# A change to a kernel

A Trainium2 kernel in Tile for eight cores. Each change is traced through the code before it is run; then its result is given, and at the end why.

## The inputs

From the reference program:

~~~python
kernel_name = 'mk_xattn_ffn_d1_seqx_r8_f5a9f1'
~~~

The reference program's inputs, by name, type and shape, before any split over the cores:

~~~text
x: bfloat16 [16, 256, 128]
ctx_1024: bfloat16 [16, 64, 128]
L0_xattn_Wk: bfloat16 [128, 128]
L0_xattn_Wv: bfloat16 [128, 128]
L0_xattn_bv: bfloat16 [128]
L0_xattn_Wq: bfloat16 [128, 128]
L0_xattn_bq: bfloat16 [128]
L0_xattn_Wo: bfloat16 [128, 128]
L0_xattn_bo: bfloat16 [128]
L0_ffn_Wr: bfloat16 [128, 8]
L0_ffn_br: bfloat16 [8]
L0_ffn_W1: bfloat16 [8, 128, 512]
L0_ffn_b1: bfloat16 [8, 512]
L0_ffn_g1: bfloat16 [8, 512]
L0_ffn_be1: bfloat16 [8, 512]
L0_ffn_W2: bfloat16 [8, 512, 128]
L0_ffn_b2: bfloat16 [8, 128]
L0_ffn_g2: bfloat16 [8, 128]
L0_ffn_be2: bfloat16 [8, 128]
~~~

## The kernel

This version passes the check below.

~~~python
import ml_dtypes
import numpy as np
from concourse import mybir
from concourse.libnrt import (
    PhysicalAddress,
    get_dma_mask_from_physical,
    logical_to_physical_core_id,
)
BF = mybir.dt.bfloat16
F16 = mybir.dt.float16
F32 = mybir.dt.float32
U32 = mybir.dt.uint32
AF = mybir.ActivationFunctionType
ALU = mybir.AluOpType
AX = mybir.AxisListType
ET = mybir.EngineType
EPS = 1e-5
CHIP = ("core_a", "core_b", "hbm")
def input_shard_spec():
    return {"x": (CHIP, None, None), "ctx_1024": (CHIP, None, None)}
def _route(arm, src_rank, dst_rank):
    base = arm.logical - arm.logical % 8
    s = logical_to_physical_core_id(base + src_rank, arm.node_id_4, trn_type="TRN2")
    d = logical_to_physical_core_id(base + dst_rank, arm.node_id_4, trn_type="TRN2")
    return PhysicalAddress.from_phys(d, node_id=arm.node_id_4), get_dma_mask_from_physical(s, d)
def kernel(tc, ins, outs):
    nc = tc.nc
    pe, act, dve, pool, sp = nc.tensor, nc.scalar, nc.vector, nc.gpsimd, nc.sync
    W = {k: ins["L0_ffn_" + k] for k in ("Wr", "br", "W1", "b1", "g1", "be1", "W2", "b2", "g2", "be2")}
    A = {k: ins["L0_xattn_" + k] for k in ("Wk", "Wv", "bv", "Wq", "bq", "Wo", "bo")}
    blob = np.zeros((128, 128 * 3 + 12 + 512), np.float32)
    eye = np.eye(128, dtype=np.float32)
    blob[:, 0:128] = eye
    blob[:, 128:256] = eye
    blob[127, 128:256] = -1.0
    blob[:, 255] = 0.0
    blob[0, 256 + 127] = 1.0
    for j in range(4):
        blob[j, 384 + j] = 1.0
        blob[j, 388 + j] = -1.0
        blob[4 + j, 388 + j] = 1.0
        blob[j, 396 + 128 * j:524 + 128 * j] = 1.0
    cdram = nc.inline_tensor(blob.astype(ml_dtypes.bfloat16), name="consts_bf")
    sb_cm = tc.sbuf_pool(name="sb", bufs=1)
    wk_cm = tc.sbuf_pool(name="wk", bufs=2)
    ps_cm = tc.psum_pool(name="ps", bufs=1)
    with sb_cm as sb, wk_cm as wk, ps_cm as ps:
        def T(shape, dt, name):
            return sb.tile(shape, dt, name=name)
        def PS(tag, shape, dt, name):
            return ps.tile(shape, dt, name=name, tag=tag, bufs={"z": 3, "h": 2, "a": 1, "s": 1, "m": 1}[tag])
        C = T([128, 908], BF, "C")
        IB = C[:, 0:128]
        X = T([128, 2, 2, 128], BF, "X")
        CTX = T([128, 128], BF, "CTX")
        WK, WQ, WV, WO = (T([128, 128], BF, n) for n in ("WK", "WQ", "WV", "WO"))
        W1 = T([128, 8, 512], BF, "W1")
        W2 = T([128, 8, 4, 128], BF, "W2")
        W1p = T([128, 8, 512], BF, "W1p")
        W2p = T([128, 8, 4, 128], BF, "W2p")
        GBR = T([16, 512], BF, "GBR")
        BQ = T([128, 2], BF, "BQ")
        BO = T([1, 128], BF, "BO")
        BR = T([1, 8], BF, "BR")
        WR = T([128, 8], BF, "WR")
        G2R = T([8, 128], BF, "G2R")
        FR = T([128, 2, 128], BF, "FR")
        B2R = T([8, 2, 128], BF, "B2R")
        ones = T([128, 128], BF, "ones")
        dve.memset(ones[:], 1.0)
        junk = T([128, 512], BF, "junk")
        dve.memset(junk[:], 0.0)
        IH = T([128, 128], F16, "IH")
        sp.dma_start(out=X[:], in_=ins["x"][:, :, :].rearrange("b (p a) d -> p b a d", a=2))
        act.dma_start(out=WQ[:], in_=A["Wq"][:, :])
        sp.dma_start(out=C[:, 0:396], in_=cdram[:, 0:396])
        act.dma_start(out=WK[:], in_=A["Wk"][:, :])
        act.preload_act_table_set("natural_log_exp_and_others")
        sp.dma_start(out=CTX[:], in_=ins["ctx_1024"][:, :, :].rearrange("b c d -> (b c) d"))
        sp.dma_start(out=WO[:], in_=A["Wo"][:, :])
        sp.dma_start(out=WV[:], in_=A["Wv"][:, :])
        pool.dma_start(out=BQ[:, 0:1], in_=A["bq"][:].rearrange("(p o) -> p o", o=1))
        pool.dma_start(out=BO[:], in_=A["bo"][:].rearrange("(o p) -> o p", o=1))
        pool.dma_start(out=BQ[:, 1:2], in_=A["bv"][:].rearrange("(p o) -> p o", o=1))
        pool.dma_start(out=GBR[0:8, :], in_=W["g1"][:, :])
        pool.dma_start(out=GBR[8:16, :], in_=W["be1"][:, :])
        pool.dma_start(out=W1p[127:128, :, :], in_=W["b1"][:, :].rearrange("(o e) f -> o e f", o=1))
        for e in range(0, 8, 2):
            sp.dma_start(out=W1[:, e:e + 2, :], in_=W["W1"][e:e + 2, :, :].rearrange("e d f -> d e f"))
            if e == 2:
                sp.dma_start(out=W2[:, 0:2], in_=W["W2"][0:2, :, :].rearrange("e (f c) d -> f e c d", c=4))
        for e in range(2, 8, 2):
            sp.dma_start(out=W2[:, e:e + 2], in_=W["W2"][e:e + 2, :, :].rearrange("e (f c) d -> f e c d", c=4))
        pool.dma_start(out=WR[:], in_=W["Wr"][:, :])
        pool.dma_start(out=BR[:], in_=W["br"][:].rearrange("(o p) -> o p", o=1))
        pool.memset(B2R[:], 0.0)
        pool.dma_start(out=C[:, 396:908], in_=cdram[:, 396:908])
        pool.memset(FR[:], 0.0)
        pool.dma_start(out=B2R[4:8], in_=W["b2"][:, :].rearrange("(g j) d -> j g d", g=2))
        pool.dma_start(out=G2R[:], in_=W["g2"][:, :])
        pool.dma_start(out=FR[4:8], in_=W["g2"][:, :].rearrange("(g j) d -> j g d", g=2))
        pool.dma_start(out=FR[8:12], in_=W["be2"][:, :].rearrange("(g j) d -> j g d", g=2))
        iota = T([128, 8], F32, "iota")
        pool.iota(iota[:], pattern=[[1, 8]], base=0, channel_multiplier=0, allow_small_or_imprecise_dtypes=True)
        eps1 = T([128, 1], F32, "eps1")
        dve.memset(eps1[:], EPS)
        xaT = T([128, 2, 256], F16, "xaT")
        dve.memset(xaT[:], 1.0)
        xnT = T([128, 4, 128], F16, "xnT")
        dve.memset(xnT[:], 1.0)
        VO = T([128, 2, 2, 128], F16, "VO")
        dve.memset(VO[:], 0.0)
        O512 = T([128, 32], BF, "O512")
        dve.memset(O512[:], 1.0 / 512)
        O128 = T([128, 32], BF, "O128")
        dve.memset(O128[:], 1.0 / 128)
        ONEH = T([1, 128], F16, "ONEH")
        dve.memset(ONEH[:], 1.0)
        jp = PS("z", [128, 512], F32, "jp")
        def warm(n, w=512, jp=jp):
            for _ in range(n):
                pe.matmul(jp[:, 0:w], lhsT=junk[:, 0:128], rhs=junk[:, 0:w], start=True, stop=True)
        XA = T([128, 4, 128], F16, "XA")
        XN = T([128, 4, 128], F16, "XN")
        st1 = T([128, 4, 6], F32, "st1")
        mv1 = T([128, 4, 2], F32, "mv1")
        lv1 = T([128, 4], F32, "lv1")
        rs1 = T([128, 4], F32, "rs1")
        P = T([128, 2, 2, 64], F16, "P")
        psm = T([128, 4], F32, "psm")
        nmx = T([128, 4], F32, "nmx")
        rinv = T([128, 4], F32, "rinv")
        PT = T([128, 2, 128], F16, "PT")
        X2 = T([128, 4, 128], F32, "X2")
        st2 = T([128, 4, 6], F32, "st2")
        mv2 = T([128, 4, 2], F32, "mv2")
        lv2s = T([128, 4], F32, "lv2s")
        rs2 = T([128, 4], F32, "rs2")
        def bn(b, src, st):
            for a in range(2):
                dve.bn_stats(st[:, 2 * b + a, :], src(2 * b + a))
        def ag(b, st, mv):
            for i in (2 * b, 2 * b + 1):
                dve.bn_aggr(mv[:, i, :], st[:, i, :])
        def rstd(b, mv, lv, rs):
            r = slice(2 * b, 2 * b + 2)
            act.activation(lv[:, r], mv[:, r, 1], AF.Ln, bias=eps1[:, 0:1])
            act.activation(rs[:, r], lv[:, r], AF.Exp, scale=-0.5)
        def norm(b, out, src, mv, rs):
            for i in (2 * b, 2 * b + 1):
                dve.tensor_scalar(out[:, i, :], src(i), mv[:, i, 0:1], rs[:, i:i + 1], op0=ALU.subtract, op1=ALU.mult)
        def turn(b, src, dst, tag="h"):
            tp = PS(tag, [128, 2, 128], F16, "tp")
            for a in range(2):
                pe.transpose(tp[:, a, :], src[:, 2 * b + a, :], IH[:])
            return lambda: act.copy(dst, tp[0:127, :, :])
        xs = lambda i: X[:, i // 2, i % 2, :]
        x2s = lambda i: X2[:, i, :]
        W1P = {}
        def prep_w1(e, tag="z"):
            w1_p = PS(tag, [128, 512], F32, "w1_p")
            pe.matmul(w1_p[:], lhsT=C[:, 128:256], rhs=W1[:, e, :], start=True, stop=True)
            return lambda eng=act.copy: eng(W1p[0:127, e, :], w1_p[0:127, :])
        GB = T([128, 8, 4, 2], BF, "GB")
        def prep_gb():
            gb_p = PS("m", [128, 4, 16], BF, "gb_p")
            for c in range(4):
                pe.transpose(gb_p[:, c, :], GBR[:, c::4], IB[0:16, 0:16])
            dve.tensor_copy(GB[:].rearrange("p e c s -> p c s e"), gb_p[:].rearrange("p c (s e) -> p c s e", s=2))
        def prep_w2(e):
            pool.tensor_tensor(W2p[:, e], W2[:, e], GB[:, e, :, 0:1].broadcast_to([128, 4, 128]), op=ALU.mult)
        CDB = T([128, 2, 4, 128], BF, "CDB")
        MSP = [T([128, 2, 128], BF, f"MSP{k}") for k in range(2)]
        MK = T([8, 4], F32, "MK")
        CDRP = {}
        CDc = T([128, 2, 2, 4], BF, "CDc")
        def rows_a(g):
            cd_p = PS("a", [128, 4, 2], F32, "cd_p")
            for j in range(4):
                for c in range(4):
                    pe.matmul(cd_p[:, j, :], lhsT=W2[:, 4 * g + j, c, :], rhs=GB[:, 4 * g + j, c, :], start=c == 0, stop=c == 3)
            act.copy(CDc[:, g].rearrange("p s j -> p j s"), cd_p[:])
        def rows_c():
            CDRP[0] = PS("a", [8, 2, 128], BF, "cdr_p")
            for g in range(2):
                pe.transpose(CDRP[0][:, g, :], CDc[:, g].rearrange("p s j -> p (s j)"), IB)
        CDR = T([8, 2, 128], BF, "CDR")
        def rows_d():
            dve.tensor_tensor(CDR[:], CDRP[0][:], B2R[:], op=ALU.add)
        def rows_e(j):
            dve.tensor_scalar(CDB[0:8, :, j, :], CDR[:], MK[:, j:j + 1], None, op0=ALU.mult)
        G2T = T([128, 8], F32, "G2T")
        DG = T([128, 8, 128], BF, "DG")
        def prep_g2t():
            g2_p = PS("s", [128, 8], BF, "g2_p")
            pe.transpose(g2_p[:], G2R[:], IB[0:8, 0:8])
            dve.tensor_copy(G2T[:], g2_p[:])
        def prep_dg(e):
            pool.tensor_scalar(DG[:, e, :], IB, G2T[:, e:e + 1], None, op0=ALU.mult)
        WRp = T([128, 8], F16, "WRp")
        def prep_wr():
            wr_p = PS("s", [128, 8], F32, "wr_p")
            pe.matmul(wr_p[:], lhsT=C[:, 128:256], rhs=WR[:], start=True, stop=False)
            pe.matmul(wr_p[:], lhsT=C[0:1, 256:384], rhs=BR[0:1, :], start=False, stop=True)
            dve.tensor_copy(WRp[:], wr_p[:])
        LG = T([128, 4, 8], F32, "LG")
        mx8 = T([128, 4, 8], F32, "mx8")
        ix8 = T([128, 4, 8], U32, "ix8")
        ixf = T([128, 4, 2], F32, "ixf")
        dl = T([128, 4], F32, "dl")
        ex = T([128, 4], F32, "ex")
        gk = T([128, 4, 2], F32, "gk")
        exq = T([128, 4], F32, "exq")
        geq = T([128, 4, 2, 8], F32, "geq")
        gate = T([128, 4, 8], F32, "gate")
        CM = T([128, 2, 2, 2, 128], BF, "CM")
        gte = T([128, 4, 2, 8], F32, "gte")
        def router(part):
            if part == 0:
                lg_p = PS("m", [128, 4, 8], F32, "lg_p")
                for i in range(4):
                    pe.matmul(lg_p[:, i, :], lhsT=xnT[:, i, :], rhs=WRp[:], start=True, stop=True)
                dve.tensor_copy(LG[:], lg_p[:])
            elif part == 1:
                for i in range(4):
                    dve.max(mx8[:, i, :], LG[:, i, :])
                for i in range(4):
                    dve.max_index(ix8[:, i, :], mx8[:, i, :], LG[:, i, :])
                dve.tensor_tensor(dl[:], mx8[:, :, 1], mx8[:, :, 0], op=ALU.subtract)
                dve.tensor_copy(ixf[:], ix8[:, :, 0:2])
            elif part == 2:
                act.activation(ex[:], dl[:], AF.Exp)
                dve.tensor_tensor(geq[:], iota[:].rearrange("p (a k e) -> p a k e", a=1, k=1).broadcast_to([128, 4, 2, 8]), ixf[:].rearrange("p a (k e) -> p a k e", e=1).broadcast_to([128, 4, 2, 8]), op=ALU.is_equal)
                dve.tensor_scalar(exq[:], ex[:], 1.0, None, op0=ALU.add)
            elif part == 3:
                dve.reciprocal(gk[:, :, 0], exq[:])
            elif part == 4:
                dve.tensor_tensor(gk[:, :, 1], gk[:, :, 0], ex[:], op=ALU.mult)
            elif part == 5:
                dve.tensor_tensor(gte[:], geq[:], gk[:].rearrange("p a (k e) -> p a k e", e=1).broadcast_to([128, 4, 2, 8]), op=ALU.mult)
            elif part == 6:
                dve.tensor_tensor(gate[:], gte[:, :, 0, :], gte[:, :, 1, :], op=ALU.add)
            else:
                for g in range(2):
                    dve.tensor_copy(CM[:, :, g, :, 8:12], gate[:, :, 4 * g:4 * g + 4].rearrange("p (b a) e -> p b a e", b=2))
        OUT = [T([128, 2, 128], BF, f"OUT{b}") for b in range(2)]
        RCV = [T([128, 7, 256], BF, f"RCV{b}") for b in range(2)]
        H, HQ, Z, ST, ACC, WW, WWQ, VEE, R1, R2, S2, MSB, PR, GC = ({} for _ in range(14))
        def mm1(i, hc):
            b, e = i // 8, i % 8
            xr = xnT[:, 2 * b:2 * b + 2, :].rearrange("p a t -> p (a t)")
            if hc == 0:
                H[i] = wk.tile([128, 4, 256], BF, name="H", bufs=4)
                HQ[i] = wk.tile([128, 4, 256], BF, name="HQ", bufs=4)
            hp = PS("h", [128, 2, 256], F32, "hp")
            for k in range(2):
                pe.matmul(hp[:, k, :], lhsT=W1p[:, e, 2 * hc + k::4], rhs=xr, start=True, stop=True)
            act.activation(H[i][:, 2 * hc:2 * hc + 2, :], hp[:], AF.Relu)
        def sq(i, hc):
            hs = slice(2 * hc, 2 * hc + 2)
            eng = pool if hc == 0 and 3 <= i < 15 else dve
            eng.tensor_tensor(HQ[i][:, hs, :], H[i][:, hs, :], H[i][:, hs, :], op=ALU.mult)
        HS, HQS = {}, {}
        def pair(i):
            HS[i] = wk.tile([128, 2, 256], BF, name="HS", bufs=3)
            dve.tensor_tensor(HS[i][:], H[i][:, 0:2, :], H[i][:, 2:4, :], op=ALU.add)
        def pairq(i):
            HQS[i] = wk.tile([128, 2, 256], BF, name="HQS", bufs=3)
            dve.tensor_tensor(HQS[i][:], HQ[i][:, 0:2, :], HQ[i][:, 2:4, :], op=ALU.add)
        def mm2(i):
            g, j, e = i // 4, i % 4, i % 8
            if j % 2 == 0:
                Z[g, j // 2] = PS("z", [128, 2, 256], F32, "zt")
            z = Z[g, j // 2]
            for c in range(4):
                pe.matmul(z[:, j % 2, :], lhsT=W2p[:, e, c, :], rhs=H[i][:, c, :], start=c == 0 and j % 2 == 0, stop=False)
        def stat(i):
            g, j = i // 4, i % 4
            if j == 0:
                ST[g] = PS("s", [128, 2, 2, 4, 32], F32, "st")
            n = 4 if i == 15 else 2
            for s, src in ((0, H[i] if i == 15 else HS[i]), (1, HQ[i] if i == 15 else HQS[i])):
                for t in range(2):
                    for c in range(n):
                        pe.matmul(ST[g][:, t, s, j, :], lhsT=src[:, c, 128 * t:128 * t + 128], rhs=O512[:], start=c == 0, stop=c == n - 1)
        def s1a(g):
            st = ST[g][:, :, :, :, 0]
            MSB[g] = MSP[g % 2]
            msq = wk.tile([128, 2, 4], F32, name="msq")
            ve = wk.tile([128, 2, 4], F32, name="ve")
            lv = wk.tile([128, 2, 4], F32, name="lv")
            VEE[g] = wk.tile([128, 2, 4], F32, name="vee")
            m = wk.tile([128, 2, 4], F32, name="m")
            dve.tensor_copy(m[:], st[:, :, 0, :])
            dve.tensor_tensor(msq[:], m[:], m[:], op=ALU.mult)
            dve.scalar_tensor_tensor(ve[:], st[:, :, 1, :], EPS, msq[:], op0=ALU.add, op1=ALU.subtract)
            dve.tensor_scalar(ve[:], ve[:], EPS, None, op0=ALU.max)
            S1[g] = m, ve, lv
        S1 = {}
        def s1c(g):
            m, ve, lv = S1[g]
            act.activation(lv[:], ve[:], AF.Ln)
            act.activation(MSB[g][:, :, 4:8], lv[:], AF.Exp, scale=0.5)
            dve.tensor_copy(MSB[g][:, :, 0:4], m[:])
            dve.tensor_scalar(VEE[g][:], ve[:], EPS, None, op0=ALU.mult)
        def s1b(g):
            r1_p = PS("m", [128, 2, 128], BF, "r1_p")
            for t in range(2):
                pe.transpose(r1_p[:, t, :], MSB[g][:, t, :], IB)
            R1[g] = wk.tile([128, 256], BF, name="R1")
            dve.tensor_copy(R1[g][:], r1_p[:].rearrange("p t d -> p (t d)"))
        def s2u(g, k):
            for j in (2 * k, 2 * k + 1):
                pe.matmul(Z[g, k][:, j % 2, :], lhsT=CDB[:, g % 2, j, :], rhs=R1[g][:], start=False, stop=j % 2 == 1)
        def s2a(g, k, e1=act, e2=dve):
            if k == 0:
                WW[g] = wk.tile([128, 4, 256], BF, name="WW")
                WWQ[g] = wk.tile([128, 4, 256], BF, name="WWQ")
            ks = slice(2 * k, 2 * k + 2)
            if e1 is act:
                act.activation(WW[g][:, ks, :], Z[g, k][:], AF.Relu)
            else:
                dve.tensor_scalar(WW[g][:, ks, :], Z[g, k][:], 0.0, None, op0=ALU.max)
            if e2 is act:
                act.activation(WWQ[g][:, ks, :], WW[g][:, ks, :], AF.Square)
            else:
                e2.tensor_tensor(WWQ[g][:, ks, :], WW[g][:, ks, :], WW[g][:, ks, :], op=ALU.mult)
        def s2b(g):
            S2[g] = PS("m", [128, 2, 2, 4, 32], F32, "s2")
            for j in range(4):
                for s, src in ((0, WW[g]), (1, WWQ[g])):
                    for t in range(2):
                        pe.matmul(S2[g][:, t, s, j, :], lhsT=src[:, j, 128 * t:128 * t + 128], rhs=O128[:], start=True, stop=True)
        LV2, MU2 = {}, {}
        def s2c(g):
            s2 = S2[g][:, :, :, :, 0]
            msq2 = wk.tile([128, 2, 4], F32, name="msq2")
            v2 = wk.tile([128, 2, 4], F32, name="v2")
            LV2[g] = wk.tile([128, 2, 4], F32, name="lv2")
            MU2[g] = wk.tile([128, 2, 4], F32, name="mu2")
            dve.tensor_copy(MU2[g][:], s2[:, :, 0, :])
            dve.tensor_tensor(msq2[:], MU2[g][:], MU2[g][:], op=ALU.mult)
            dve.tensor_tensor(v2[:], s2[:, :, 1, :], msq2[:], op=ALU.subtract)
            dve.scalar_tensor_tensor(v2[:], v2[:], 0.0, VEE[g][:], op0=ALU.max, op1=ALU.add)
            V2[g] = v2
        V2 = {}
        CMF = {g: T([128, 2, 4], F32, f"CMF{g}") for g in (2, 3)}
        def s2l(g):
            act.activation(LV2[g][:], V2[g][:], AF.Ln)
            act.activation(LV2[g][:], LV2[g][:], AF.Exp, scale=-0.5)
        def s2d(g):
            b, gg = g // 2, g % 2
            cm = CM[:, b, gg]
            gsl = gate[:, 2 * b:2 * b + 2, 4 * gg:4 * gg + 4]
            if g >= 2:
                dve.tensor_tensor(CMF[g][:], LV2[g][:], gsl, op=ALU.mult)
                dve.scalar_tensor_tensor(cm[:, :, 4:8], CMF[g][:], -1.0, MU2[g][:], op0=ALU.mult, op1=ALU.mult)
                return
            dve.tensor_tensor(cm[:, :, 0:4], LV2[g][:], gsl, op=ALU.mult)
            dve.scalar_tensor_tensor(cm[:, :, 4:8], cm[:, :, 0:4], -1.0, MU2[g][:], op0=ALU.mult, op1=ALU.mult)
        def s2e(g):
            r2_p = PS("m", [128, 2, 128], BF, "r2_p")
            for t in range(2):
                pe.transpose(r2_p[:, t, :], CM[:, g // 2, g % 2, t, :], IB)
            R2[g] = wk.tile([128, 256], BF, name="R2")
            dve.tensor_copy(R2[g][:], r2_p[:].rearrange("p t d -> p (t d)"))
        BCF = {}
        def s2f(g):
            BCF[g] = wk.tile([128, 4, 256], BF, name="BCF")
            row = tc.dram_tile([4, 256], BF, name=f"row{g}")
            sp.dma_start(out=row[:, :], in_=R2[g][0:4, :])
            sp.dma_start(out=BCF[g][:], in_=row[:, :].rearrange("(o j) t -> o j t", o=1).broadcast_to([128, 4, 256]))
        def s3d(g, k, eng=dve):
            if k == 0:
                PR[g] = wk.tile([128, 4, 256], BF, name="PR")
            ks = slice(2 * k, 2 * k + 2)
            eng.tensor_tensor(PR[g][:, ks, :], BCF[g][:, ks, :], WW[g][:, ks, :], op=ALU.mult)
        def s3b(g, k):
            gg, b = g % 2, g // 2
            if k == 0:
                if gg == 0:
                    ACC[b] = PS("a", [128, 2, 128], F32, "acc")
                for t in range(2):
                    pe.matmul(ACC[b][:, t, :], lhsT=R2[g][:, 128 * t:128 * t + 128], rhs=FR[:, gg, :], start=gg == 0 and t == 0, stop=False)
            for t in range(2):
                for j in (2 * k, 2 * k + 1):
                    pe.matmul(ACC[b][:, t, :], lhsT=PR[g][:, j, 128 * t:128 * t + 128], rhs=DG[:, 4 * gg + j, :], start=False, stop=gg == 1 and j == 3 and t == 1)
            if gg == 1 and k == 1:
                dve.tensor_tensor(OUT[b][:], ACC[b][:], X2[:, 2 * b:2 * b + 2, :], op=ALU.add)
        Y = {}
        def scaled_a(g, u):
            for j in range(4):
                for t in range(2):
                    pe.matmul(u[t][:, j, :], lhsT=WW[g][:, j, 128 * t:128 * t + 128], rhs=DG[:, 4 * (g % 2) + j, :], start=True, stop=True)
            Y[g] = T([128, 2, 4, 128], BF, f"Y{g}")
            return u
        def scaled_b(g, u):
            dve.tensor_tensor(Y[g][:, 0], u[0][:], CMF[g][:, 0, :].rearrange("p (j d) -> p j d", d=1).broadcast_to([128, 4, 128]), op=ALU.mult)
            for j in range(4):
                act.mul(Y[g][:, 1, j, :], u[1][:, j, :], CMF[g][:, 1, j:j + 1])
        def fold(g):
            if g == 2:
                ACC[1] = PS("a", [128, 2, 128], F32, "acc")
            for t in range(2):
                pe.matmul(ACC[1][:, t, :], lhsT=R2[g][:, 128 * t:128 * t + 128], rhs=FR[:, g % 2, :], start=g == 2 and t == 0, stop=False)
        def scaled_c(g):
            for j in range(4):
                for t in range(2):
                    pe.matmul(ACC[1][:, t, :], lhsT=IB, rhs=Y[g][:, t, j, :], start=False, stop=g == 3 and j == 3 and t == 1)
        def nmax(b, t_p):
            dve.tensor_reduce(nmx[:, 2 * b:2 * b + 2], t_p[:], axis=AX.X, op=ALU.max, negate=True)
        def expo(b, t_p):
            for a in range(2):
                i = 2 * b + a
                act.activation(P[:, b, a, :], t_p[:, a, :], AF.Exp, bias=nmx[:, i:i + 1], accum_out=psm[:, i:i + 1])
        def scores(b, tag):
            t_p = PS(tag, [128, 2, 64], F32, "t_p")
            for a in range(2):
                pe.matmul(t_p[:, a, :], lhsT=xaT[:, b, 128 * a:128 * a + 128], rhs=MQ[:, 64 * b:64 * b + 64], start=True, stop=True)
            return t_p
        def ptrans(b, tag="h"):
            pt_p = PS(tag, [128, 128], F16, "pt_p")
            pe.transpose(pt_p[:], P[:, b].rearrange("p a k -> p (a k)"), IH[:])
            dve.tensor_copy(PT[:, b, :], pt_p[:])
            dve.reciprocal(rinv[:, 2 * b:2 * b + 2], psm[:, 2 * b:2 * b + 2])
        def attend(b, tag="s"):
            o_p = PS(tag, [128, 2, 128], F32, "o_p")
            pe.matmul(o_p[:], lhsT=PT[:, b, :], rhs=VO[:, b], start=True, stop=True)
            for a in range(2):
                i = 2 * b + a
                dve.scalar_tensor_tensor(X2[:, i, :], o_p[:, a, :], rinv[:, i:i + 1], X[:, b, a, :], op0=ALU.mult, op1=ALU.add)
        with tc.manual_schedule(engines={ET.PE, ET.Activation, ET.DVE, ET.Pool}):
            warm(6)
            bn(0, xs, st1)
            ag(0, st1, mv1)
            rstd(0, mv1, lv1, rs1)
            WQC = T([128, 128], F16, "WQC")
            dve.tensor_tensor(WQC[:, 0:127], WQ[:, 0:127], WQ[:, 127:128].broadcast_to([128, 127]), op=ALU.subtract)
            dve.bn_stats(st1[:, 2, :], X[:, 1, 0, :])
            dve.tensor_copy(IH[:], IB)
            dve.tensor_copy(WQC[:, 127:128], BQ[:, 0:1])
            norm(0, XA, xs, mv1, rs1)
            gt_p = PS("m", [128, 128], F32, "gt_p")
            pe.matmul(gt_p[:], lhsT=WK[:], rhs=WQC[:], start=True, stop=True)
            cT_p = PS("a", [128, 128], BF, "cT_p")
            pe.transpose(cT_p[:], CTX[:], IB)
            wo_p = PS("s", [128, 128], BF, "wo_p")
            pe.transpose(wo_p[:], WO[:], IB)
            GT = T([128, 128], F16, "GT")
            act.mul(GT[:], gt_p[:], float(1.0 / np.sqrt(128.0)))
            cdup = T([128, 2, 2, 64], BF, "cdup")
            act.copy(cdup[:], cT_p[:].rearrange("p (b o k) -> p b o k", b=2, o=1).broadcast_to([128, 2, 2, 64]))
            woT = T([128, 128], BF, "woT")
            dve.tensor_copy(woT[:], wo_p[:])
            x0 = turn(0, XA, xaT[0:127, 0, :].rearrange("p (a t) -> p a t", a=2))
            x0()
            m_p = PS("m", [128, 128], F32, "m_p")
            pe.matmul(m_p[:], lhsT=GT[:], rhs=cdup[:, :, 0, :], start=True, stop=True)
            dve.bn_stats(st1[:, 3, :], X[:, 1, 1, :])
            MQ = T([128, 128], F16, "MQ")
            dve.tensor_copy(MQ[:], m_p[:])
            hv_p = PS("h", [128, 128], F32, "hv_p")
            pe.matmul(hv_p[:], lhsT=WV[:], rhs=woT[:], start=True, stop=True)
            HV = T([128, 128], F16, "HV")
            act.copy(HV[:], hv_p[:])
            ag(1, st1, mv1)
            t0 = scores(0, "s")
            nmax(0, t0)
            rstd(1, mv1, lv1, rs1)
            vo_p = PS("a", [128, 2, 128], F32, "vo_p")
            for b in range(2):
                pe.matmul(vo_p[:, b, :], lhsT=cdup[:, b].rearrange("p a k -> p (a k)"), rhs=HV[:], start=True, stop=False)
                pe.matmul(vo_p[:, b, :], lhsT=ones[0:1, :], rhs=BO[0:1, :], start=False, stop=False)
                pe.matmul(vo_p[:, b, :], lhsT=BQ[:, 1:2].broadcast_to([128, 128]), rhs=woT[:], start=False, stop=True)
            expo(0, t0)
            norm(1, XA, xs, mv1, rs1)
            act.copy(VO[0:64, :, 0, :], vo_p[0:64, :, :])
            act.copy(VO[64:128, :, 1, :], vo_p[64:128, :, :])
            ptrans(0)
            w0 = prep_w1(0)
            w0()
            attend(0)
            x1 = turn(1, XA, xaT[0:127, 1, :].rearrange("p (a t) -> p a t", a=2))
            x1()
            w1 = prep_w1(1)
            w1()
            bn(0, x2s, st2)
            ag(0, st2, mv2)
            rstd(0, mv2, lv2s, rs2)
            dve.tensor_copy(MK[:], C[0:8, 388:392])
            w2 = prep_w1(2)
            prep_gb()
            warm(1)
            w2()
            t1 = scores(1, "m")
            norm(0, XN, x2s, mv2, rs2)
            warm(1)
            nmax(1, t1)
            n0 = turn(0, XN, xnT[0:127, 0:2, :])
            n0()
            prep_w2(0)
            prep_w2(1)
            w3 = prep_w1(3, "a")
            def sqs(i):
                if i >= 1:
                    pairq(i - 1)
                sq(i, 0)
                if i < 15:
                    sq(i, 1)
                    pair(i)
                else:
                    sq(i, 1)
            for e in range(2, 8):
                prep_w2(e)
            w3(dve.tensor_copy)
            for z0 in (MSP[0], MSP[1], CDB, CM):
                dve.memset(z0[:], 0.0)
            for i in range(16):
                q, r = i // 4, i % 4
                if q >= 1 and r == 1:
                    s1a(q - 1)
                mm1(i, 0)
                mm1(i, 1)
                if i == 0:
                    expo(1, t1)
                    prep_wr()
                if i == 1:
                    prep_g2t()
                if i == 2:
                    attend(1, "m")
                if 1 <= i < 5:
                    prep_w1(3 + i, "a")(dve.tensor_copy if i < 2 else act.copy)
                if i == 2:
                    bn(1, x2s, st2)
                    ag(1, st2, mv2)
                    rstd(1, mv2, lv2s, rs2)
                if q >= 1 and r == 1:
                    s1c(q - 1)
                if q >= 2 and r == 0:
                    s2l(q - 2)
                if r != 2 or q == 0:
                    sqs(i)
                if i == 2:
                    norm(1, XN, x2s, mv2, rs2)
                if 3 <= i < 7:
                    prep_dg(2 * i - 6)
                    prep_dg(2 * i - 5)
                if q >= 2 and r == 0:
                    s2d(q - 2)
                if i == 12:
                    s3d(0, 0)
                    s3d(0, 1)
                if i >= 1:
                    mm2(i - 1)
                if q >= 2 and r == 1:
                    s2e(q - 2)
                    s2f(q - 2)
                if i == 13:
                    s3b(0, 0)
                if q >= 1 and r == 2:
                    s1b(q - 1)
                    sqs(i)
                if i == 3:
                    n1 = turn(1, XN, xnT[0:127, 2:4, :], "m")
                    n1()
                if i == 1:
                    ptrans(1, "m")
                if i == 5:
                    rows_c()
                    rows_d()
                if i >= 1:
                    stat(i - 1)
                if i == 13:
                    s3b(0, 1)
                if i == 4:
                    router(0)
                if i == 5:
                    for j in range(4):
                        rows_e(j)
                    router(1)
                if i == 6:
                    router(2)
                    router(3)
                if 2 <= i < 4:
                    rows_a(i - 2)
                if q >= 1 and r == 2:
                    s2u(q - 1, 0)
                    s2a(q - 1, 0)
                    s2u(q - 1, 1)
                    s2a(q - 1, 1)
                if i == 7:
                    for part in (4, 5, 6, 7):
                        router(part)
                if i == 15:
                    s3d(1, 0, pool)
                    s3d(1, 1, pool)
                if q >= 1 and r == 3:
                    s2b(q - 1)
                    s2c(q - 1)
            mm2(15)
            stat(15)
            uz = PS("z", [128, 4, 128], F32, "uz")
            jq = uz[:].rearrange("p j d -> p (j d)")
            s1a(3)
            s1c(3)
            s2l(2)
            s2d(2)
            u2 = scaled_a(2, [PS("h", [128, 4, 128], F32, "u_p") for t in range(2)])
            warm(2, 512, jq)
            s1b(3)
            s3b(1, 0)
            s3b(1, 1)
        o = outs[0][:, :, :].rearrange("(r b) (p a) d -> p r b (a d)", b=2, a=2)
        with tc.collective(replica_groups=[list(range(8))], shared_outs=[RCV[0][:], RCV[1][:]], sems=2) as cc:
            def send(arm, b):
                pa, mask = _route(arm, arm.logical % 8, 0)
                cc.remote_dma(RCV[b][:, arm.logical % 8 - 1], OUT[b][:].rearrange("p a d -> p (a d)"), remote_sem=cc.sems[b], pid=pa.pnc, routing_id=pa.rid, dma_engine_mask=mask)
            for arm in tc.SwitchCoreId([ET.Pool], n=256):
                if arm.logical % 8:
                    send(arm, 0)
                else:
                    cc.wait_entry_barrier(synchronizes=[RCV[0][:], RCV[1][:]])
            with tc.manual_schedule(engines={ET.PE, ET.Activation, ET.DVE, ET.Pool}):
                s2u(3, 0)
                s2u(3, 1)
                s2e(2)
                s2a(3, 0, act, act)
                s2a(3, 1, dve, dve)
                scaled_b(2, u2)
                u3 = scaled_a(3, [PS("s", [128, 4, 128], F32, "us"), uz])
                s2b(3)
                fold(2)
                scaled_c(2)
                jr = PS("h", [128, 512], F32, "jr")
                s2c(3)
                warm(2, 512, jr)
                s2l(3)
                s2d(3)
                s2e(3)
                scaled_b(3, u3)
                fold(3)
                scaled_c(3)
                dve.tensor_tensor(OUT[1][:], ACC[1][:], X2[:, 2:4, :], op=ALU.add)
            for arm in tc.SwitchCoreId([ET.Pool, ET.SP], n=256):
                if arm.logical % 8:
                    send(arm, 1)
                else:
                    total = sum(_route(arm, r, 0)[1].bit_count() for r in range(1, 8))
                    for b in range(2):
                        sp.dma_start(out=o[:, 0, b], in_=OUT[b][:].rearrange("p a d -> p (a d)"))
                        cc.wait_inc(cc.sems[b], total, acquire=[RCV[b][:]])
                        sp.dma_start(out=o[:, 1:8, b], in_=RCV[b][:])
~~~

## The check

Each version is built for the chip and then run in the instruction-level simulator with its race detector on. The run must end, and the outputs must be finite and agree with the reference within bounds. A version can fail by a data race, a semaphore race, a deadlock, NaN or inf, wrong values, a read of memory that it has not written, or a refusal by the build. The simulator fills memory that was never written with NaN and refuses most reads of bytes that still belong to an earlier tile. Tile gives a tile its slot at its first write; tiles of one tag take their slots in the order in which the code first writes them, while other ready work may be reordered; a deadlock over slots is found when the kernel is built. The race detector takes semaphore waits and drains, with what follows from them, as order. Queue order serves between TensorE's matmuls and transposes, except in the row-tile case below; on another engine it does not order a compute instruction's write after an earlier compute instruction's read, whatever the distance. It also counts as data races, when nothing orders them, two engines on one PSUM bank and 32-partition quadrant, reads included; two matmuls from different row tiles of one tiling mode into one bank and quadrant; and two Pool instructions in which different Q7 cores both read or both write the same 16 partitions, the cores being counted from each operand's start partition. A wait on an engine's compute instruction covers its earlier compute instructions. Most reads of SBUF or PSUM bytes last written under another tensor's name are refused, padding included.

## Change 1, to the kernel above

~~~diff
--- before.py
+++ after.py
@@ -278,8 +278,8 @@
             g, j = i // 4, i % 4
             if j == 0:
                 ST[g] = PS("s", [128, 2, 2, 4, 32], F32, "st")
-            n = 4 if i == 15 else 2
-            for s, src in ((0, H[i] if i == 15 else HS[i]), (1, HQ[i] if i == 15 else HQS[i])):
+            n = 2 if i in HS else 4
+            for s, src in ((0, HS.get(i, H[i])), (1, HQS.get(i, HQ[i]))):
                 for t in range(2):
                     for c in range(n):
                         pe.matmul(ST[g][:, t, s, j, :], lhsT=src[:, c, 128 * t:128 * t + 128], rhs=O512[:], start=c == 0, stop=c == n - 1)
@@ -501,15 +501,14 @@
             prep_w2(0)
             prep_w2(1)
             w3 = prep_w1(3, "a")
+            def paired(i):
+                return 4 <= i < 14 and i % 4 != 3
             def sqs(i):
-                if i >= 1:
+                if paired(i - 1):
+                    pair(i - 1)
                     pairq(i - 1)
                 sq(i, 0)
-                if i < 15:
-                    sq(i, 1)
-                    pair(i)
-                else:
-                    sq(i, 1)
+                sq(i, 1)
             for e in range(2, 8):
                 prep_w2(e)
             w3(dve.tensor_copy)
@@ -568,7 +567,9 @@
                 if i == 5:
                     rows_c()
                     rows_d()
-                if i >= 1:
+                if paired(i - 2):
+                    stat(i - 2)
+                if i >= 1 and not paired(i - 1):
                     stat(i - 1)
                 if i == 13:
                     s3b(0, 1)
~~~

### Trace

1. The hunks, in order.
 - Hunk 1, `stat`: the chunk count becomes `n = 2 if i in HS else 4`, with sources `HS.get(i, H[i])` and `HQS.get(i, HQ[i])`. It touches the SBUF rings H, HQ (4 slots), HS, HQS (3 slots) and the PSUM tile ST (tag "s", one slot).
 - Hunk 2, `paired` and `sqs`: only i in 4..13 with i%4 != 3 are paired, that is 4, 5, 6, 8, 9, 10, 12, 13. `pair(i-1)` and `pairq(i-1)` now both run in `sqs(i)`.
 - Hunk 3, the loop: a paired i has its `stat` at trip i+2, an unpaired i at trip i+1.
 No shape, tag, pool or semaphore is added.

2. Is every stat issued exactly once? The calls by trip:
 - Trips 1 to 4: stat 0, 1, 2, 3.
 - Trip 5: `paired(3)` is false and `paired(4)` is true, so none.
 - Trip 6: stat 4. Trip 7: stat 5 (`paired(6)` holds back 6).
 - Trip 8: stat 6, then stat 7.
 - Trip 9: none. Trip 10: 8. Trip 11: 9. Trip 12: 10, then 11.
 - Trip 13: none. Trip 14: 12. Trip 15: 13, then 14, since `paired(14)` fails on `i < 14`.
 - After the loop: `stat(15)`.
 All sixteen appear once, in ascending order. At trip 0 `paired(-1)` and `paired(-2)` are false.

3. Does `stat` find the right dictionary state while the code is traced? For i=4, `pair(4)` and `pairq(4)` run in `sqs(5)` at trip 5, and `stat(4)` is at trip 6. For i=5, `sqs(6)` is the late call under `if q >= 1 and r == 2`, still in trip 6; `stat(5)` is at trip 7. For i=13, `sqs(14)` is the late call at trip 14 and `stat(13)` is at trip 15. For i=6, `sqs(7)` runs at trip 7 and `stat(6)` at trip 8. Both entries exist every time, so n=2 fits both sources. For an unpaired i neither dictionary ever gets the key, so n=4 fits the [128,4,256] tiles. The default `H[i]` is evaluated eagerly, but `mm1(i, 0)` has made both `H[i]` and `HQ[i]`. No KeyError and no index past 2 chunks.

4. Are the values right? `pair` adds chunks 0:2 to 2:4, so two chunks carry all 512 hidden entries. Unpaired, four matmuls with O512 (1/512) sum the same entries without the bf16 rounding of the pair sum. The mean and mean square are the same quantities, slightly more exact for 0 to 3, 7, 11 and 14.

5. Do consumers read ST after it is complete? `s1a(0)` is at trip 5, `s1a(1)` at trip 9 and `s1a(2)` at trip 13. Groups need stats 0..3 (done at trip 4), 4..7 (trip 8) and 8..11 (trip 12). `s1a(3)` follows `stat(15)`. The double stat at trips 8 and 12 is what closes this: leaving 7 or 11 unpaired puts it before the next trip's `s1a`.

6. The "s" slot: could ST[1] be first written while ST[0] is still needed? `stat(4)` at trip 6 comes after `s1a(0)` at trip 5. ST[2] starts at trip 10 after `s1a(1)` at 9, and ST[3] at trip 14 after `s1a(2)` at 13. `prep_wr` (trip 0) and `prep_g2t` (trip 1) use "s" before `stat(0)`, as their lines stand earlier in those trips. No later "s" user falls between until "us" after the loop. The slot waits point only backwards.

7. PSUM accumulation. ST has 2·2·4·32 = 512 fp32, one bank. Each (t, s, j) group runs `start=c == 0` through `stop=c == n - 1` with no other group inside. The Trainium skill's PSUM page says a start clears the written bits, not the data, of the whole bank; a finished group therefore keeps its sums. The same holds for two stats in a row.

8. The H ring, four slots. H[i] is first written by ACT at trip i and takes the slot of H[i-4]. Readers of H[i-4] are `mm2(i-4)` at trip i-3, `pair(i-4)` in `sqs(i-3)`, or the direct stat at trip i-3. Numbers: H[7] at trip 7 against `stat(3)` at trip 4; H[10] at trip 10 against `pair(6)` at trip 7; H[11] at trip 11 against `stat(7)` at trip 8. All earlier. The delayed stats of paired i read HS, not H.

9. The HQ ring is the sharper case, since TensorE now reads HQ directly at 0 to 3, 7, 11 and 14, while `sq` writes a new tile from two engines: Pool for hc 0 when 3 ≤ i < 15, DVE for hc 1. Could the DVE half overwrite bytes TensorE still reads, if only the Pool half, the first write, waits for the slot? Checked without relying on that:
 - HQ[4] at trip 4 against `stat(0)` (trip 1): DVE's `attend(1, "m")` at trip 2 reads a TensorE result issued after it.
 - HQ[5] and HQ[6] against `stat(1)` (trip 2) and `stat(2)` (trip 3): DVE's `s1a(0)` at trip 5 precedes both `sqs(5)` and `sqs(6)` and reads ST[0], which includes those stats.
 - HQ[7] against `stat(3)`: the same `s1a(0)`.
 - HQ[11] against `stat(7)`: `s1a(1)` at trip 9. HQ[15] against `stat(11)`: `s1a(2)` at trip 13.
 A wait on TensorE covers its earlier instructions, so DVE is ordered in every case. For paired i the reader of HQ is `pairq`, at least one trip earlier than the reuse (HQ[4] read at trip 5, slot written at trip 8); that tile release is Tile's to order against the new writers.

10. The HS and HQS rings, three slots. First writes: 4 at trip 5, 5 at 6, 6 at 7, 8 at 9, 9 at 10, 10 at 11, 12 at 13, 13 at 14. HS[8] takes HS[4]'s slot, last read by `stat(4)` at trip 6. HS[9] against `stat(5)` at trip 7, HS[10] against `stat(6)` at 8, HS[12] against `stat(8)` at 10, HS[13] against `stat(9)` at 11. Each reader is earlier in the code.

11. Deadlock. With engines kept in the written order, a cycle needs an instruction waiting for a later one. The new waits are: TensorE stat at trip i+1 on `sq` at trip i (Pool or DVE), stat at i+2 on `pairq` at i+1, and slot waits on earlier trips. For trip 2, DVE's `attend(1)` waits on TensorE after `stat(0)`, which waits on DVE's trip 0 squares. Every edge points backwards.

12. Legality and space. `src[:, c, ...]` with c up to 3 is a 128-column bf16 SBUF operand on all 128 partitions, a form `stat(15)` already needed. `pair` keeps its dtype and engine, PSUM output is still fp32, and no tile grew. Pool operands all still start at partition 0.

13. Weighing. The riskiest new access is TensorE's direct read of HQ whose slot is rewritten by both Pool and DVE four trips on; `s1a(q - 1)` at r == 1, plus the trip 2 `attend`, orders DVE behind it. The schedule of stats meets each `s1a`. No fault was found; the forecast is that the version passes.

Verdict before the run: it passes the check (chance of passing: 94 in 100).

### Result

The version passed the check.

## Why change 1 passed

A near version read memory that it had not written, or went out of bounds:

~~~text
concourse.bass_interp.WorkerFailure: Worker process crashed during simulation: 1 (exit code 1), 2 (exit code 1), 3 (exit code 1), 4 (exit code 1), 5 (exit code 1), 6 (exit code 1), 7 (exit code 1), 8 (exit code 1)
Worker 1 raised RuntimeError: Attempt to read data for psum tensor st_1053 (id: 81) accessed memory that's potentially conflicting with
- st_854 (line 51, id: 66)
(The other workers' errors are in this exception's `raised`, and on stderr.)
~~~

From that version to this one:

~~~diff
--- before.py
+++ after.py
@@ -503,5 +503,5 @@
             w3 = prep_w1(3, "a")
             def paired(i):
-                return i >= 4 and i % 4 != 3
+                return 4 <= i < 14 and i % 4 != 3
             def sqs(i):
                 if paired(i - 1):
~~~

The place where this could break most easily is the tail of group 3. `stat` for a paired i runs at trip i+2, and the loop ends at trip 15. After it only `stat(15)` is issued. A paired 14 would need a trip 16 that does not exist. The bound `4 <= i < 14` leaves 14 unpaired, so at trip 15 `if paired(i - 2)` issues stat 13 and `not paired(i - 1)` issues stat 14. `stat(15)` then completes ST[3] before `s1a(3)`.

The near version had `i >= 4 and i % 4 != 3`, which pairs 14. Trip 15 then skips stat 14, and nothing issues it later, so the j=2 columns of ST[3] are never written. `s1a(3)` reads all four j through `ST[g][:, :, :, :, 0]`. Tag "s" has one slot, so those bytes still belong to an earlier `st` tile. The message names `st_1053` conflicting with `st_854`, likely ST[3] and ST[2]. The rule, a refusal to read bytes last written under another tile, comes from the check and the message; the missing call comes from the code.

Groups 0 to 2 are complete because 3, 7 and 11 are unpaired: stats 6 and 7 both run at trip 8, stats 10 and 11 at trip 12, before `s1a` at trips 9 and 13.

The trace in hindsight. Step 2 decided it: "Trip 15: 13, then 14, since `paired(14)` fails on `i < 14`", which is the exact call the near version lost. Step 5 then matched the stats to each `s1a`. Step 13 ranks the HQ slot reuse as riskiest, while the near version failed on the coverage that step 2 had closed.

Step 8 is false in "Readers of H[i-4] are `mm2(i-4)` at trip i-3, `pair(i-4)` in `sqs(i-3)`, or the direct stat": `sq` also reads `H[i][:, hs, :]`, at trip i-4, on DVE and for some trips Pool. That is earlier still, so the step's close stands. The pass agrees with steps 6 and 8 to 11 on slots and deadlock in the simulator; it settles nothing about the chip.

To carry over. When a loop's consumer is delayed by one more trip for some indices, list every call through the last trip and the code after the loop, and check that each part of an accumulated tile is written before its whole-tile read.
